# A change to a kernel

A Trainium2 kernel in raw Bass. Each change is traced through the code before it is run; then its result is given, and at the end why.

## The inputs

From the reference program:

~~~python
kernel_name = 'mk_flamingo_gated_d2_seqx_r8_370c61'
~~~

The reference program's inputs, by name, type and shape:

~~~text
x: float32 [64, 64, 128]
ctx_1024: float32 [64, 64, 128]
g_xattn: float32 [2]
g_ffn: float32 [2]
L0_xattn_wq_w: float32 [128, 128]
L0_xattn_wq_b: float32 [128]
L0_xattn_wk_w: float32 [128, 128]
L0_xattn_wk_b: float32 [128]
L0_xattn_wv_w: float32 [128, 128]
L0_xattn_wv_b: float32 [128]
L0_xattn_wo_w: float32 [128, 128]
L0_xattn_wo_b: float32 [128]
L0_ffn_Wg: float32 [128, 8]
L0_ffn_W1: float32 [8, 128, 256]
L0_ffn_W2: float32 [8, 128, 256]
L0_ffn_W3: float32 [8, 256, 128]
L1_xattn_w_sim: float32 [384]
L1_xattn_b_sim: float32 [1]
L1_xattn_W_qv: float32 [512, 128]
L1_xattn_b_qv: float32 [128]
L1_ffn_Wg: float32 [8, 128]
L1_ffn_bg: float32 [8]
L1_ffn_W1: float32 [8, 64, 128]
L1_ffn_W2: float32 [8, 128, 64]
~~~

## The kernel

This version passes the check below. Parts that the changes do not touch are left out, as marked.

~~~python
from contextlib import ExitStack
import numpy as np
import concourse.bass as bass
from concourse import mybir
F32 = mybir.dt.float32
BF16 = mybir.dt.bfloat16
F32R = mybir.dt.float32r
U32 = mybir.dt.uint32
ACT = mybir.ActivationFunctionType
ALU = mybir.AluOpType
AX = mybir.AxisListType.X
P = 128
D = 128
L = 64
NH = 16
DH = D // NH
NG = 4
HG = NH // NG
# ... lines 19 to 22 left out
TOKENS = 64 * L
# ... lines 24 to 28 left out
PACK = 10
# ... lines 30 to 37 left out
CH = TOKENS // P
UA = CH // 2
UH = UA // HALVES
UT = UH + 3
U4 = CH // 4
# ... lines 43 to 50 stand in the diff
    0, 128, 132, 134, 142, 144, 272, 288, 352, 354, 356, 358)
C_N = C_BD + 2 * NB
R_BO, R_BQV, R_BG = 0, 128, 256
R_N = 264
def constants():
# ... lines 56 to 58 left out
    c[p, C_KM + (p % 32) // DH] = 1
# ... lines 60 to 70 left out
    half = PACK // 2
# ... lines 72 to 74 left out
    far = np.zeros((2, P + 4 * P), np.float32)
# ... lines 76 to 81 left out
def flamingo(nc, x, ctx_tok, ctx_t, wq, wk, wv, wo, cols, rows, gates, consts, far,
             f0_wg, f0_w12, f0_w3, wqv, f1_wg, f1_w1, f1_w2, out):
    with ExitStack() as stack:
        def sb(name, shape, dt=F32):
            return stack.enter_context(nc.sbuf_tensor(name, shape, dt))
        def sem(name):
            return stack.enter_context(nc.semaphore(name))
        xs = sb("xs", [P, CH, D])
        ln = sb("ln", [P, CH, 2])
        cst = sb("cst", [P, C_N])
        colv = sb("colv", [P, 6])
        rowv = sb("rowv", [P, R_N])
        rsum = sb("rsum", [P, 2, D])
        rpart = sb("rpart", [P, 3, 2, D], BF16)
        rbias = sb("rbias", [P, 2, D], BF16)
        gate = sb("gate", [P, 5])
        tg = sb("tg", [P, 4])
        bvb = sb("bvb", [P, P])
        farf = sb("farf", [2, 5 * P])
        farb = sb("farb", [2, 5 * P], BF16)
        half = sb("half", [P, 4])
        stat = sb("stat", [P, 2, 4, 6])
        mv = sb("mv", [P, 2, 4, 2])
        ve = sb("ve", [P, 2, 4])
        wq_s, wk_s, wv_s, wo_s = (sb(n, [P, D]) for n in ("wq_s", "wk_s", "wv_s", "wo_s"))
        wv_eo = sb("wv_eo", [P, 2, D])
        bqs = sb("bqs", [P, 1])
        bkm = sb("bkm", [P, HG])
        xn = sb("xn", [P, 2, 4, D])
        cT = sb("cT", [P, 2, 4 * P])
        xT = sb("xT", [P, 2, 4 * P])
        QK = sb("QK", [P, U4, 4 * P])
        QT = QK[:, 0:U4 // 2, :].rearrange("p u (a t) -> p (u a) t", t=2 * P).rearrange("p (s g) t -> p s g t", s=2)
        Kb = QK[:, U4 // 2:U4, :].rearrange("p u (a t) -> p (u a) t", t=2 * P).rearrange("p (s g) t -> p s g t", s=2)
# ... lines 116 to 123 left out
        f0g_s = sb("f0g_s", [P, E])
# ... lines 125 to 209 left out
        def xc(u):
            return (xT[:, 0, :], xT[:, 1, :], PT[:, 2, :], PT[:, 3, :])[u % UG]
# ... lines 212 to 215 left out
        ident = cst[:, C_ID:C_ID + P]
        iota = cst[:, C_IO:C_IO + E]
        bank = [stack.enter_context(nc.psum_tensor(f"bank{i}", [P, 512], F32)) for i in range(8)]
# ... lines 219 to 226 stand in the diff
        zeroed = sem("zeroed")
# ... lines 228 to 235 stand in the diff
                names[name] = sem(name)
            return names[name]
        START_AT_ONE = {
# ... lines 239 to 245 stand in the diff
                eng.sem_inc(S(name), 1)
        block = stack.enter_context(nc.Block())
        x_v = x.rearrange("(t p) c -> p t c", p=P)
        out_v = out.rearrange("(t p) c -> p t c", p=P)
        ctx_v = ctx_tok.rearrange("(t p) c -> p t c", p=P)
# ... lines 251 to 257 stand in the diff
            with eng.Fori(0, turns) as i:
                for s in range(2):
                    body(i * 2 + (first + s), s, ahead)
            for u in range(first + 2 * turns, units):
# ... lines 262 to 267 stand in the diff
            with eng.Fori(0, (behind - loop) // 2) as i:
                for k in range(2):
                    it(i * 2 + (loop + k), (loop + k) % 2)
            for u in range(behind, end):
                it(u, u % 2)
        def wait(eng, semaphore, value):
            if not isinstance(value, int) or value > 0:
                eng.wait_ge(semaphore, value)
        def blocks(eng, step, first, last):
            with eng.Fori(0, last - first) as i:
                for q in range(TURN):
# ... lines 279 to 295 stand in the diff
            sp.dma_start(f1g_s[:], f1_wg).then_inc(ld_f1, 16)
            sp.dma_start(f1w1_s[:], f1_w1).then_inc(ld_f1, 16)
            sp.dma_start(f1w2_s[:], f1_w2).then_inc(ld_f1, 16)
            def half_sent(h):
                sp.wait_ge(zeroed, 16 * E * HALVES)
                sp.wait_ge(S("tails"), 16 * E * (h + 1))
                sp.wait_ge(S("table"), h + 1)
                for i in range(2):
                    sp.wait_ge(sent_s[i], 32 * UH * (h + 1))
            def first_of(t):
                return sp.value_load(table[0:1, 1, t:t + 1], min_val=0, max_val=HALVES * ROWS - P)
            def b_load(t, r):
                sp.dma_start(xb[:, t % 4, :], sent[bass.ds(r, P), :]).then_inc(ld_b[t % 4], 16)
            def c_tokens(u):
                sp.wait_ge(S("a_s"), NG * UA)
                sp.dma_start(QK[:, u, :].rearrange("p (c d) -> p c d", d=D), ctx_v[:, 4 * u:4 * u + 4, :]).then_inc(ld_cC, 16)
            def c_columns(u):
                sp.wait_ge(S("a_pt"), NG * UA)
                sp.dma_start(ctxT[:, u, :], ctx_t[:, 4 * P * u:4 * P * (u + 1)]).then_inc(ld_cC, 16)
            for u in range(UA - 2):
                sp.wait_ge(S("a_v"), u + 1)
                sp.dma_start(cT[:, u % 2, 0:2 * P], ctx_t[:, 2 * P * (u + 2):2 * P * (u + 3)]).then_inc(ld_cT[u % 2], 16)
                if u == 1:
                    sp.wait_ge(fill, 11)
                    for h in range(HALVES):
                        for e in range(E):
                            r = h * ROWS + E * REGION + P * e
                            sp.dma_start(sent[r:r + P, :], zero[:]).then_inc(zeroed, 16)
# ... lines 324 to 327 left out
            for t in range(4, NB):
# ... lines 329 to 331 left out
                sp.wait_ge(S("b_xt"), t - 3)
# ... lines 333 to 335 left out
                if 10 <= t < 10 + 4 * U4 and t % 4 == 2:
                    c_columns((t - 10) // 4)
                if 10 <= t < 10 + 4 * U4 and t % 4 == 0:
                    c_tokens((t - 10) // 4)
            with sp.Fori(0, U4, 1) as u:
                sp.wait_ge(S("d_x"), 1 + u * 4 + 4)
                sp.dma_start(out_v[:, bass.ds(u * 4, 4), :], xs[:, bass.ds(u * 4, 4), :]).then_inc(S("stored"), 16)
            sp.wait_ge(S("stored"), 16 * U4)
        @block.gpsimd
        def _(pool):
            start_at_one(pool, "gpsimd")
            for c, value in enumerate((EPS, 1.0, -0.5, float(np.e))):
                nc.gpsimd.memset(half[:, c:c + 1], value).then_inc(fill, 1)
            nc.gpsimd.memset(rbias[:], 0.0).then_inc(fill, 1)
            nc.gpsimd.memset(wv_eo[:], 0.0).then_inc(fill, 1)
            nc.gpsimd.memset(zero[:], 0.0).then_inc(fill, 1)
            nc.gpsimd.memset(onb[:], 1.0).then_inc(fill, 1)
# ... lines 353 to 359 stand in the diff
                h = k % 2
                nc.gpsimd.tensor_tensor(ve[:, h, 0:n], mv[:, h, 0:n, 1], half[:, 0:1].to_broadcast([P, n]), ALU.add).then_inc(S(f"ve{k // 3}"), 1)
                pool.wait_ge(S(f"ve{k // 3}"), stats_units[k] + u + 1)
                nc.gpsimd.tensor_copy(ln[:, bass.ds(u * n, n), 0], mv[:, h, 0:n, 0])
                nc.gpsimd.tensor_tensor(ln[:, bass.ds(u * n, n), 1], ve[:, h, 0:n], half[:, 2:3].to_broadcast([P, n]), ALU.pow).then_inc(S(f"ln{k}"), 1)
            def second_weight(k, u, n):
                pool.wait_ge(S("dif"), gated[k] + u + 1)
                nc.gpsimd.tensor_tensor(pe2[:, 0:n], half[:, 3:4].to_broadcast([P, n]), dif[:, 0:n], ALU.pow).then_inc(S("second"), 1)
            def send(u, s, behind=None):
                wait_alone(pool, S("r_row"), u + 1)
                rows = xr_end if isinstance(u, int) and u == UA - 1 else xr[:, s]
                for k in range(2):
                    for c in range(2):
                        if behind:
                            pool.wait_ge(S("b_xt"), behind[2 * k + c])
                        nc.gpsimd.indirect_dma_start(sent, bass.IndirectOffsetOnAxis(ap=rowu[:, s, 2 * k + c:2 * k + c + 1], axis=0),
                                                     rows[:, c, :], None).then_inc(sent_s[s], 16)
            def fetch(u, columns, *behind):
# ... lines 378 to 383 left out
                for i, j in enumerate(columns):
                    if u < UG:
                        pool.wait_ge(S("b_xt"), NBH + 5 + 35 * (8 * u + j) // 32)
                    else:
# ... lines 388 to 394 stand in the diff
                pool.wait_ge(S("w12_h"), e + 1)
                nc.gpsimd.tensor_tensor(f0w12_l[:, bass.ds(e, 1), :], f0w12_s[:, bass.ds(e, 1), :], f0w12_h[:, bass.ds(e, 1), :],
                                        ALU.subtract).then_inc(S("w12_l"), 1)
# ... lines 398 to 408 left out
            with pool.Fori(0, E // 2) as i:
# ... lines 410 to 440 left out
            def low_part(u):
                pool.wait_ge(S("d_xhs"), u + 1)
                nc.gpsimd.tensor_tensor(xTl[:, u % 2, :], xT[:, u % 2, :], xTh[:, u % 2, :], ALU.subtract).then_inc(S("d_xls"), 1)
# ... lines 444 to 478 left out
            for u in range(UG, U4):
                low_part(u)
                second_weight(3, u, 4)
                if u < U4 - 2:
                    rstd(3, u + 2, 4)
# ... lines 484 to 506 stand in the diff
            def a_pts(u, g):
                a.wait_ge(S("a_pt"), u * 4 + (g + 1))
                if g == 0:
                    a.wait_ge(S("a_pv"), 1 + u)
                nc.scalar.activation(PT[:, g, :], bank[6 + g % 2][:], ACT.Copy).then_inc(S("a_pts"), 1)
# ... lines 512 to 519 stand in the diff
            def it_a(u, s):
                if not isinstance(u, int):
                    a.wait_ge(ld_f0, 32)
                    nc.scalar.activation(f0w12_h[:, bass.ds(u - 3, 1), :], f0w12_s[:, bass.ds(u - 3, 1), :], ACT.Copy).then_inc(S("w12_h"), 1)
                if has(u):
                    a_pts(u, 0)
# ... lines 526 to 532 stand in the diff
                if has(u):
                    a_pts(u, 2)
                    a_pts(u, 3)
# ... lines 536 to 542 stand in the diff
                    a_exp(u + 1, 1 - s, 3)
            pipelined(a, it_a, -3, 3, UT, UA)
# ... lines 545 to 563 left out
            def c_xts(u):
                a.wait_ge(S("c_xt"), u + 1)
                wait(a, S("c_y"), u - 3)
                nc.scalar.activation(xc(u), bank[5][:], ACT.Copy).then_inc(S("c_xts"), 1)
            def c_e3(u):
                a.wait_ge(S("c_xt"), u + 1)
                nc.scalar.activation(e3[:], bank[5][:], ACT.Identity, bias=colv[:, W2S:W2S + 1],
                                     scale=colv[:, W3S:W3S + 1]).then_inc(S("c_e3"), 1)
            def c_exp(u, s):
                a.wait_ge(S("c_nmx"), u + 1)
                for k in range(4):
                    last = nc.scalar.activation(Pc[:, s, k, :], bank[S_BANK[u // UG]][:, P * k:P * (k + 1)], ACT.Exp,
                                                bias=nmx[:, k:k + 1], accum_out=sm[:, s, k:k + 1])
# ... lines 577 to 591 left out
            def d_xts(u):
                a.wait_ge(S("d_xt"), u + 1)
                nc.scalar.activation(xT[:, u % 2, :], bank[5][:], ACT.Copy).then_inc(S("d_xts"), 1)
# ... lines 595 to 614 left out
            for t in range(NB + 3):
# ... lines 616 to 624 left out
                if t == 8:
                    a.wait_ge(ld_f1, 48)
# ... lines 627 to 641 left out
            def d_gelu(u, k):
                a.wait_ge(S("d_h"), u * 4 + (k + 1))
                wait(a, S("d_hgg"), u * 4 + k)
                nc.scalar.activation(hg[:, k % 2, :], bank[(S_BANK[u // UG], 2)[k % 2]][:], ACT.Gelu).then_inc(S("d_gelu"), 1)
            def d_hts(u, k):
                a.wait_ge(S("d_ht"), 1 + u * 4 + (k + 1))
                wait(a, S("d_y"), u * 4 + k)
# ... lines 649 to 678 left out
        def _(v):
            start_at_one(v, "vector")
            def sums(k, u, n):
                wait_alone(v, S(f"mv{k}"), 1 + u * n)
                if k:
                    wait_alone(v, S(WRITTEN[k]), 1 + (u + 1) * WRITES[k])
                for c in range(n):
                    nc.vector.bn_stats(stat[:, k % 2, c, :], xs[:, u * n + c, :]).then_inc(S(f"bn{k // 3}"), 1)
            def moments(k, u, n):
                wait_alone(v, S(f"ln{k}"), 1 + u)
                wait_alone(v, S(f"bn{k // 3}"), CH * (k % 3) + u * n + n)
                for c in range(n):
                    nc.vector.bn_aggr(mv[:, k % 2, c, :], stat[:, k % 2, c, :]).then_inc(S(f"mv{k}"), 1)
# ... lines 692 to 694 left out
            def norm(u, n, dst, signal, k=0):
                if k:
                    v.wait_ge(S(f"ln{k}"), 2 + u)
                for c in range(n):
                    last = nc.vector.tensor_scalar(dst[:, c, :], xs[:, u * n + c, :], ln[:, u * n + c, 0:1],
                                                   ln[:, u * n + c, 1:2], ALU.subtract, ALU.mult)
                last.then_inc(S(signal), 1)
# ... lines 702 to 718 stand in the diff
                                             cst[:, C_VM:C_VM + 2].unsqueeze(1).unsqueeze(1).to_broadcast([P, 4, NH // 2, 2]))
            last.then_inc(prep, 1)
# ... lines 721 to 727 stand in the diff
            nc.vector.tensor_scalar(rowv[:, R_BO:R_BO + D], rowv[:, R_BO:R_BO + D], tg[:, 0:1], None, ALU.mult).then_inc(prep, 1)
            for e in range(2):
                last = nc.vector.tensor_copy(wv_eo[:, e, :].rearrange("p (h e d) -> p h e d", e=2, d=DH)[:, :, e, :],
                                             wv_s[:].rearrange("p (h e d) -> p h e d", e=2, d=DH)[:, :, e, :])
# ... lines 732 to 746 stand in the diff
            def a_vs(u, s):
                v.wait_ge(S("a_v"), u + 1)
# ... lines 749 to 755 left out
            def a_sub(u, s, g):
                v.wait_ge(S("a_max"), u * 4 + (g + 1))
                nc.vector.tensor_tensor(Pr[:, s, g, :].rearrange("p (m k) -> p m k", k=L), scores(g),
                                        mx[:, g, :].unsqueeze(2).to_broadcast([P, 8, L]), ALU.subtract).then_inc(S("a_sub"), 1)
# ... lines 760 to 762 left out
            def a_nrm(u):
                v.wait_ge(S("a_rec"), u + 1)
                o = bank[5][:, 0:NH * 18].rearrange("p (m c) -> p m c", c=18)
                nc.vector.tensor_tensor(att[:].rearrange("p (m e d) -> p m e d", e=2, d=DH),
                                        o[:, :, 0:16].rearrange("p m (e d) -> p m e d", e=2),
                                        rec[:].unsqueeze(3).to_broadcast([P, NH, 2, DH]), ALU.mult).then_inc(S("a_nrm"), 1)
            def a_x(u):
                v.wait_ge(S("a_y"), u + 1)
                xu = xs[:, bass.ds(u * 2, 2), :] if not isinstance(u, int) else xs[:, 2 * u:2 * u + 2, :]
                nc.vector.tensor_tensor(xu, bank[2][:, 2 * P:4 * P].rearrange("p (c d) -> p c d", d=D), xu, ALU.add).then_inc(S("a_x"), 1)
            def logits(k, u, n, scores):
                v.wait_ge(S("lgp"), gated[k] + u + 1)
                if k == 3:
                    nc.vector.tensor_tensor(lg[:, 0:n, :], scores, rowv[:, R_BG:R_BG + E].unsqueeze(1).to_broadcast([P, n, E]),
                                            ALU.add).then_inc(S("lgs"), 1)
# ... lines 778 to 783 left out
            def experts(k, u, n):
                v.wait_ge(S("top"), gated[k] * 2 + u * n + n)
                nc.vector.tensor_tensor(dif[:, 0:n], top[:, 0:n, 1], top[:, 0:n, 0], ALU.subtract).then_inc(S("dif"), 1)
# ... lines 787 to 791 left out
            def one_hot(k, u, n):
                v.wait_ge(S("idf"), gated[k] + u + 1)
                for h in range(2):
                    nc.vector.tensor_tensor(oh[:, h, 0:n, :], iota.unsqueeze(1).to_broadcast([P, n, E]),
                                            idf[:, 0:n, h:h + 1].to_broadcast([P, n, E]), ALU.is_equal).then_inc(S("oh"), 1)
            def denominator(k, u, n):
                v.wait_ge(S("second"), gated[k] + u + 1)
                nc.vector.tensor_scalar(den[:, 0:n], pe2[:, 0:n], 1.0, None, ALU.add).then_inc(S("den"), 1)
# ... lines 800 to 802 left out
            def first_weight(k, u, n, g, factor, w1):
                v.wait_ge(S("den"), gated[k] * 2 + u * 2 + 2)
                nc.vector.tensor_scalar(w1, den[:, 0:n], tg[:, g:g + 1], factor, ALU.mult, ALU.mult).then_inc(S("w"), 1)
            def second_weight(k, u, n, w1, w2):
                v.wait_ge(S("w"), gated[k] * 2 + u * 2 + 1)
                nc.vector.tensor_tensor(w2, w1, pe2[:, 0:n], ALU.mult).then_inc(S("w"), 1)
# ... lines 809 to 812 left out
            def r_mask(w):
                v.wait_ge(S("oh"), w * 2 + 2)
                nc.vector.tensor_tensor(chosen[:], oh[:, 0, 0:2, :], oh[:, 1, 0:2, :], ALU.add).then_inc(S("r_m"), 1)
            def r_pos(w):
# ... lines 817 to 820 left out
                nc.vector.tensor_tensor(pos[:], bank[3][:, RK:RK + 2 * E].rearrange("p (c e) -> p c e", e=E),
                                        run[:].unsqueeze(1).to_broadcast([P, 2, E]), ALU.add).then_inc(S("r_pos"), 1)
            def r_own(w):
                v.wait_ge(S("r_pos"), w + 1)
                nc.vector.tensor_tensor(ohp[:], oh[:, :, 0:2, :], pos[:].unsqueeze(1).to_broadcast([P, 2, 2, E]), ALU.mult).then_inc(S("r_ohp"), 1)
# ... lines 826 to 841 left out
            def t_count(h):
# ... lines 843 to 846 left out
                if h == 0:
                    v.wait_ge(S("tail"), 1)
                    nc.vector.tensor_copy(run[:], cst[:, C_RG + E:C_RG + 2 * E]).then_inc(S("r_new"), 1)
# ... lines 850 to 877 left out
            def t_first(h):
# ... lines 879 to 883 left out
                nc.vector.scalar_tensor_tensor(first_row[:, h:h + 1], ej[:], float(REGION), cn[:], ALU.mult, ALU.add).then_inc(S("t_col"), 1)
# ... lines 885 to 902 left out
            def back_shift(h):
                stepped()
                then(nc.vector.tensor_tensor(eqd[:], eqd[:], shift[:, h, :].unsqueeze(1).to_broadcast([P, 4 * UH, E]), ALU.mult))
            def back_row(h):
                stepped()
                then(nc.vector.tensor_reduce(bkf[:], eqd[:], AX, ALU.add))
                stepped()
                nc.vector.tensor_tensor(half_of(back, h), half_of(kept_row, h), bkf[:], ALU.add).then_inc(S("back"), 1)
            def kept_weight(w, k):
                return kept_w[:, bass.ds(w, 1), 2 * k:2 * k + 2].rearrange("p a c -> p (a c)")
            def it_a(u, s):
                if isinstance(u, int) and u == UT:
                    t_count(0)
                if isinstance(u, int) and u == UT + 1:
                    t_read(0)
                if has(u - 3):
                    r_pos(u - 3)
                    denominator(1, u - 3, 2)
                    r_own(u - 3)
# ... lines 922 to 934 stand in the diff
                if has(u - 2):
                    r_ln(u - 2, s)
# ... lines 937 to 940 left out
                if isinstance(u, int) and u == UT:
# ... lines 942 to 944 left out
                if isinstance(u, int) and u == UT:
# ... lines 946 to 948 left out
                if isinstance(u, int) and u == UT:
# ... lines 950 to 964 left out
                if isinstance(u, int) and u == UT:
# ... lines 966 to 977 left out
                    experts(1, u - 2, 2)
                if has(u - 1):
# ... lines 980 to 985 stand in the diff
                    r_mask(u - 2)
# ... lines 987 to 993 stand in the diff
                    v.wait_ge(S("b_xts"), t + 1)
                    nc.vector.tensor_tensor(xbl[:, k, :], bank[4][:, 0:P], xbh[:, k, :], ALU.subtract).then_inc(S("b_xls"), 1)
                if first >= 1 and last >= -1:
# ... lines 997 to 999 left out
                    nc.vector.tensor_tensor(act[:, 1 - k, :], sil[:, 1 - k, :], bank[1 - k][:, HID:2 * HID], ALU.mult).then_inc(S("b_act"), 1)
# ... lines 1001 to 1038 left out
            def c_nmx(u):
                v.wait_ge(S("c_rmx"), u + 1)
                nc.vector.tensor_scalar(nmx[:], rmx[:], -1.0, None, ALU.mult).then_inc(S("c_nmx"), 1)
                nc.vector.tensor_scalar(mcol[:], rmx[:], gate[:, 4:5], None, ALU.add).then_inc(S("c_mcol"), 1)
# ... lines 1043 to 1047 left out
            def c_bsub(u):
                v.wait_ge(S("c_bm"), u + 1)
                nc.vector.tensor_tensor(brow[:], maxima(u), bm[:].unsqueeze(2).to_broadcast([4, 2, L]), ALU.subtract).then_inc(S("c_bsub"), 1)
            def c_bs(u):
                v.wait_ge(S("c_bexp"), u + 1)
                nc.vector.tensor_reduce(bs[:], brow[:], AX, ALU.add).then_inc(S("c_bs"), 1)
# ... lines 1054 to 1056 left out
            def c_wrow(u):
                v.wait_ge(S("c_bs"), u * 2 + 2)
                nc.vector.tensor_tensor(wrow[:].rearrange("p (b l) -> p b l", l=L), brow[:],
                                        br[:].unsqueeze(2).to_broadcast([4, 2, L]), ALU.mult).then_inc(S("c_wrow"), 1)
            def c_wbd(u):
                v.wait_ge(S("c_wt"), u + 1)
                nc.vector.tensor_tensor(wbd[:], bank[OWN_BANK[u // UG]][:, 4:8].unsqueeze(2).to_broadcast([P, 4, 2]),
                                        cst[:, C_BI:C_BI + 2].unsqueeze(1).to_broadcast([P, 4, 2]), ALU.mult).then_inc(S("c_wbd"), 1)
# ... lines 1065 to 1067 left out
            def c_ehc(u, s):
                v.wait_ge(S("c_hcs"), u + 1)
                nc.vector.tensor_tensor(ehc[:, s, :].rearrange("p (b l) -> p b l", l=L),
                                        xc(u).rearrange("p (b l) -> p b l", l=L),
                                        hc[:].unsqueeze(2).to_broadcast([P, 8, L]), ALU.mult).then_inc(S("c_ehc"), 1)
# ... lines 1073 to 1335 left out
            for end in (UG, U4):
# ... lines 1337 to 1340 left out
                norm(first + 1, 4, xn[:, 1], "d_ln", 3)
# ... lines 1342 to 1350 left out
                    it_d(u, end)
        @block.tensor
# ... lines 1353 to 1360 stand in the diff
                last.then_inc(S(done), 1)
# ... lines 1362 to 1370 stand in the diff
                for b in range(4):
                    for e in range(2):
                        last = mm(bank[5][L * e:L * (e + 1), P * b:P * (b + 1)], cT[:, s, L * b:L * (b + 1)],
                                  wv_eo[:, e, :], start=True, stop=True)
                last.then_inc(S("a_v"), 1)
# ... lines 1376 to 1386 stand in the diff
                        t = P * p + L * b
                        last = mm(bank[g % 2][L * b:L * (b + 1), 256 * p:256 * (p + 1)], QT[:, s, g, t:t + L],
                                  Kb[:, s, :, t:t + L], start=True, stop=True)
                last.then_inc(S("a_s"), 1)
            def a_pt(u, s, g):
                pe.wait_ge(S("a_exp"), u * 4 + (g + 1))
                wait(pe, S("a_pts"), u * 4 + g)
                transposes("a_pt", bank[6 + g % 2], lambda c: Pr[:, s, g, P * c:P * (c + 1)], 4)
            def a_pv(u, s, g):
# ... lines 1396 to 1398 left out
                for p in range(2):
                    for h in range(2):
                        for b in range(2):
                            m = (p * 8 + 2 * g + h) * 18
                            c = P * (2 * p + h) + L * b
                            last = mm(bank[5][L * b:L * (b + 1), m:m + 18], PT[:, g, c:c + L],
# ... lines 1405 to 1420 left out
            def r_x(w, s):
                pe.wait_ge(S("r_ln"), w + 1)
                pe.wait_ge(S("r_run"), w + 1)
                rows = xr_end if isinstance(w, int) and w == UA - 1 else xr[:, s]
                transposes("r_xt", bank[3], lambda c: rows[:, c, :], 2)
            def r_lg(w):
                pe.wait_ge(S("r_xts"), w + 1)
                for c in range(2):
                    last = mm(bank[3][:, 2 * P + E * c:2 * P + E * (c + 1)], xT[:, 1, P * c:P * (c + 1)], f0g_s[:], start=True, stop=True)
                last.then_inc(S("lgp"), 1)
            def r_rank(w):
                pe.wait_ge(S("r_m"), w + 1)
                of = [bank[3][:, RK + E * c:RK + E * (c + 1)] for c in range(3)]
                mm(of[0], upb[:], chosen[:, 0, :], start=True, stop=True)
                mm(of[1], onb[:], chosen[:, 0, :], start=True, stop=False)
                mm(of[1], upb[:], chosen[:, 1, :], start=False, stop=True)
                mm(of[2], onb[:], chosen[:, 0, :], start=True, stop=False)
                mm(of[2], onb[:], chosen[:, 1, :], start=False, stop=True).then_inc(S("r_rank"), 1)
            def t_row(h):
                n = NW if h == 0 else NB - NW
                pe.wait_ge(S("t_col"), h + 1)
                mm(bank[3][0:1, TB:TB + NBH], first_row[:, h:h + 1], cst[:, C_ID + h * NBH:C_ID + (h + 1) * NBH], start=True, stop=True)
                for k in range(2):
# ... lines 1444 to 1457 stand in the diff
                    a_v(u, s)
                if has(u + 1):
# ... lines 1460 to 1466 stand in the diff
                if has(u - 2):
                    r_x(u - 2, s)
                if has(u):
# ... lines 1470 to 1477 stand in the diff
                    a_y(u - 1)
                if has(u - 2):
                    r_lg(u - 2)
                if has(u + 1):
                    a_s(u + 1, 1 - s, 3)
                if has(u):
                    a_pv(u, s, 0)
                    a_pv(u, s, 1)
                    a_pv(u, s, 2)
                    a_pv(u, s, 3)
                if isinstance(u, int) and u == UT:
                    pe.wait_ge(S("lgs"), u - 1)
                    t_row(0)
            pipelined(pe, it_a, -3, 3, UT, UA)
            pe.wait_ge(S("table"), 1)
            pe.wait_ge(ld_f0, 32)
# ... lines 1494 to 1505 left out
            def b_step(t):
# ... lines 1507 to 1513 left out
                if first >= 1 and last >= -1:
# ... lines 1515 to 1519 left out
                    mm(bank[1 - k][:], xbl[:, 1 - k, :], high, start=False, stop=True).then_inc(S("b_hg"), 1)
# ... lines 1521 to 1731 left out
def kernel(**inputs):
# ... lines 1733 to 1735 left out
    consts, far = constants()
# ... lines 1737 to 1766 left out
~~~

## The check

Each version is built for the chip and then run in the instruction-level simulator with its race detector on. The run must end, and the outputs must be finite and agree with the reference within bounds. A version can fail by a data race, a semaphore race, a deadlock, NaN or inf, wrong values, a read of memory that it has not written, or a refusal by the build. The simulator fills memory that was never written with NaN and refuses most reads of bytes that still belong to an earlier tile. The race detector takes semaphore waits and drains, with what follows from them, as order. Queue order serves between TensorE's matmuls and transposes, except in the row-tile case below; on another engine it does not order a compute instruction's write after an earlier compute instruction's read, whatever the distance. It also counts as data races, when nothing orders them, two engines on one PSUM bank and 32-partition quadrant, reads included; two matmuls from different row tiles of one tiling mode into one bank and quadrant; and two Pool instructions in which different Q7 cores both read or both write the same 16 partitions, the cores being counted from each operand's start partition. A wait on an engine's compute instruction covers its earlier compute instructions. Most reads of SBUF or PSUM bytes last written under another tensor's name are refused, padding included.

## Change 1, to the kernel above

~~~diff
--- before.py
+++ after.py
@@ -43,8 +43,8 @@
 UG = U4 // HALVES
 S_BANK, OWN_BANK = (7, 3), (3, 7)
 LG_FIRST = 2
-X_FIRST = (0, 4, 12, 20, CH)
-stats_units = {0: 0, 1: U4, 2: U4 + UA, 3: 0}
+X_FIRST = (0, 2, 4, 12, CH)
+stats_units = {0: 1, 1: U4 + 1, 2: U4 + UA + 1, 3: 0}
 gated = {1: 0, 3: UA}
 BQ, BK, BV, W1S, W2S, W3S = range(6)
 C_ID, C_KM, C_VM, C_IO, C_BI, C_UP, C_RG, C_TR, C_P, C_RW, C_MK, C_BD = (
@@ -219,8 +219,8 @@
         sent = nc.dram_tensor("sent", (HALVES * ROWS, D), F32, kind="Internal").ap()
         done = [nc.dram_tensor(f"done{h}", (NBH * P, D), F32, kind="Internal").ap() for h in range(HALVES)]
         ld_x = [sem(f"ld_x{i}") for i in range(4)]
-        ld_small, ld_attn, ld_f0g, ld_f0, ld_c, ld_f1 = (
-            sem(n) for n in ("ld_small", "ld_attn", "ld_f0g", "ld_f0", "ld_c", "ld_f1"))
+        ld_first, ld_small, ld_attn, ld_f0, ld_c, ld_f1 = (
+            sem(n) for n in ("ld_first", "ld_small", "ld_attn", "ld_f0", "ld_c", "ld_f1"))
         ld_cT = [sem(f"ld_cT{i}") for i in range(2)]
         ld_cC = sem("ld_cC")
         sent_s = [sem(f"sent{i}") for i in range(2)]
@@ -228,8 +228,7 @@
         ld_b = [sem(f"ld_b{i}") for i in range(4)]
         st_b = [sem(f"st_b{i}") for i in range(4)]
         back_s = [sem(f"back{i}") for i in range(3)]
-        fill, prep, prep_pe, prep_act, prep_b0 = (
-            sem(n) for n in ("fill", "prep", "prep_pe", "prep_act", "prep_b0"))
+        fill, prep, prep_pe, prep_act = (sem(n) for n in ("fill", "prep", "prep_pe", "prep_act"))
         names = {}
         def S(name):
             if name not in names:
@@ -239,7 +238,7 @@
             "vector": ("a_x", "a_nrm", "c_x", "c_sum", "d_hgg", "d_x", "mv0", "mv1", "mv2", "mv3"),
             "scalar": ("a_pts", "d_gelu", "d_hts"),
             "tensor": ("a_pv", "d_ht", "d_y"),
-            "gpsimd": ("ln0", "ln1", "ln2", "ln3"),
+            "gpsimd": ("ln1", "ln2", "ln3"),
         }
         def start_at_one(eng, which):
             for name in START_AT_ONE[which]:
@@ -251,7 +250,7 @@
         def wait_alone(eng, semaphore, value):
             if not isinstance(value, int):
                 eng.compute_val(value)
-            eng.wait_ge(ld_small, 80)
+            eng.wait_ge(ld_small, 64)
             eng.wait_ge(semaphore, value)
         def skewed(eng, units, first, ahead, body):
             turns = (units - first - ahead) // 2
@@ -262,6 +261,8 @@
                 body(u, (u - first) % 2, units - 1 - u)
         def has(u, units=UA):
             return not isinstance(u, int) or 0 <= u < units
+        def begun(u):
+            return isinstance(u, int) and u <= -2
         def pipelined(eng, it, first, loop, behind, end):
             for u in range(first, loop):
                 it(u, u % 2)
@@ -279,17 +280,22 @@
                     step(i * TURN + (TURN * first + q), q, TURN, 4)
         @block.sync
         def _(sp):
-            sp.dma_start(xs[:, 0:4, :], x_v[:, 0:4, :]).then_inc(ld_x[0], 16)
-            sp.dma_start(cst[:], consts).then_inc(ld_small, 16)
-            sp.dma_start(colv[:], cols).then_inc(ld_small, 16)
-            sp.dma_start(rowv[:], rows.partition_broadcast(P)).then_inc(ld_small, 16)
-            sp.dma_start(gate[:], gates.partition_broadcast(P)).then_inc(ld_small, 16)
-            sp.dma_start(farf[:], far).then_inc(ld_small, 16)
-            for s in range(2):
-                sp.dma_start(cT[:, s, 0:2 * P], ctx_t[:, 2 * P * s:2 * P * (s + 1)]).then_inc(ld_cT[s], 16)
-            for i in range(1, 4):
+            def x_load(i):
                 some = slice(X_FIRST[i], X_FIRST[i + 1])
                 sp.dma_start(xs[:, some, :], x_v[:, some, :]).then_inc(ld_x[i], 16)
+            def first_columns(s):
+                sp.dma_start(cT[:, s, 0:2 * P], ctx_t[:, 2 * P * s:2 * P * (s + 1)]).then_inc(ld_cT[s], 16)
+            x_load(0)
+            sp.dma_start(cst[:], consts).then_inc(ld_first, 16)
+            first_columns(0)
+            x_load(1)
+            first_columns(1)
+            sp.dma_start(gate[:], gates.partition_broadcast(P)).then_inc(ld_small, 16)
+            x_load(2)
+            sp.dma_start(rowv[:], rows.partition_broadcast(P)).then_inc(ld_small, 16)
+            sp.dma_start(farf[:], far).then_inc(ld_small, 16)
+            sp.dma_start(f0g_s[:], f0_wg).then_inc(ld_small, 16)
+            x_load(3)
             sp.dma_start(f0w12_s[:], f0_w12).then_inc(ld_f0, 16)
             sp.dma_start(f0w3_s[:], f0_w3).then_inc(ld_f0, 16)
             sp.dma_start(wqv_s[:], wqv).then_inc(ld_c, 16)
@@ -353,7 +359,6 @@
             nc.gpsimd.memset(chosen[:], 0.0).then_inc(fill, 1)
             nc.gpsimd.memset(QK[:, 0:U4 // 2, :], 0.0).then_inc(fill, 1)
             nc.gpsimd.memset(w1c[:], 0.0).then_inc(fill, 1)
-            pool.dma_start(f0g_s[:], f0_wg).then_inc(ld_f0g, 16)
             pool.wait_ge(fill, 11)
             def rstd(k, u, n):
                 pool.wait_ge(S(f"mv{k}"), 1 + u * n + n)
@@ -388,7 +393,13 @@
                         pool.wait_ge(S(behind[i][0]), behind[i][1])
                     nc.gpsimd.indirect_dma_start(yg[:, s, j, :], None, done[u // (U4 // HALVES)],
                                                  bass.IndirectOffsetOnAxis(ap=gidx[:, s, j:j + 1], axis=0)).then_inc(back_s[s], 16)
-            with pool.Fori(0, U4) as u:
+            for i in range(2):
+                two = slice(2 * i, 2 * i + 2)
+                pool.wait_ge(S("mv0"), 1 + 2 * i + 2)
+                nc.gpsimd.tensor_tensor(ve[:, 0, two], mv[:, 0, two, 1], half[:, 0:1].to_broadcast([P, 2]), ALU.add).then_inc(S("ve0"), 1)
+                pool.wait_ge(S("ve0"), i + 1)
+                nc.gpsimd.tensor_tensor(ln[:, two, 1], ve[:, 0, two], half[:, 2:3].to_broadcast([P, 2]), ALU.pow).then_inc(S("ln0"), 1)
+            with pool.Fori(1, U4) as u:
                 rstd(0, u, 4)
             rstd(1, 0, 2)
             def w12_low(e):
@@ -484,23 +495,36 @@
         @block.scalar
         def _(a):
             start_at_one(a, "scalar")
-            for w_s, w in ((wq_s, wq), (wk_s, wk), (wv_s, wv), (wo_s, wo)):
-                a.dma_start(w_s[:], w).then_inc(ld_attn, 16)
-            a.wait_ge(ld_small, 80)
-            nc.scalar.activation(tg[:], gate[:, 0:4], ACT.Tanh).then_inc(prep_act, 1)
+            a.dma_start(colv[:], cols).then_inc(ld_first, 16)
+            for w_s, w, signal in ((wk_s, wk, ld_first), (wq_s, wq, ld_first), (wv_s, wv, ld_attn), (wo_s, wo, ld_attn)):
+                a.dma_start(w_s[:], w).then_inc(signal, 16)
+            a.wait_ge(ld_first, 64)
             nc.scalar.activation(bqs[:], colv[:, BQ:BQ + 1], ACT.Copy, scale=float(DH) ** -0.5).then_inc(prep_act, 1)
             def a_xts(u):
                 a.wait_ge(S("a_xt"), u + 1)
                 nc.scalar.activation(xT[:, 0, 0:2 * P], bank[4][:, 0:2 * P], ACT.Copy).then_inc(S("a_xts"), 1)
+            def a_qs(s, g):
+                rows_g = slice(32 * g, 32 * (g + 1))
+                return nc.scalar.activation(QT[rows_g, s, g, :], bank[4][rows_g, 0:2 * P], ACT.Identity, bias=bqs[rows_g], scale=float(DH) ** -0.5)
+            def a_ks(s):
+                for j in range(HG):
+                    last = nc.scalar.activation(Kb[:, s, j, :], bank[4][:, 2 * P:4 * P], ACT.Identity,
+                                                bias=bkm[:, j:j + 1], scale=cst[:, C_KM + j:C_KM + j + 1])
+                return last
             def a_qks(u, s):
                 a.wait_ge(S("a_qk"), u + 1)
                 for g in range(NG):
-                    rows_g = slice(32 * g, 32 * (g + 1))
-                    nc.scalar.activation(QT[rows_g, s, g, :], bank[4][rows_g, 0:2 * P], ACT.Identity, bias=bqs[rows_g], scale=float(DH) ** -0.5)
-                for j in range(HG):
-                    last = nc.scalar.activation(Kb[:, s, j, :], bank[4][:, 2 * P:4 * P], ACT.Identity,
-                                                bias=bkm[:, j:j + 1], scale=cst[:, C_KM + j:C_KM + j + 1])
-                last.then_inc(S("a_qks"), 1)
+                    a_qs(s, g)
+                a_ks(s).then_inc(S("a_qks"), 1)
+            def first_keys():
+                a.wait_ge(prep_pe, 1)
+                a.wait_ge(prep, 1)
+                a_ks(0)
+            def first_queries():
+                a.wait_ge(S("a_qk"), 1)
+                a.wait_ge(fill, 11)
+                for g in range(NG):
+                    a_qs(0, g).then_inc(prep_act, 1)
             def a_exp(u, s, g):
                 a.wait_ge(S("a_sub"), u * 4 + (g + 1))
                 nc.scalar.activation(Pr[:, s, g, :], Pr[:, s, g, :], ACT.Exp).then_inc(S("a_exp"), 1)
@@ -512,8 +536,11 @@
             def a_ats(u):
                 a.wait_ge(S("a_at"), u + 1)
                 nc.scalar.activation(attT[:], bank[2][:, 0:2 * P], ACT.Copy).then_inc(S("a_ats"), 1)
-            a.wait_ge(prep, 3)
-            a.wait_ge(fill, 11)
+            first_keys()
+            a_xts(0)
+            first_queries()
+            a.wait_ge(ld_small, 64)
+            nc.scalar.activation(tg[:], gate[:, 0:4], ACT.Tanh).then_inc(prep_act, 1)
             def r_xts(v):
                 a.wait_ge(S("r_xt"), v + 1)
                 nc.scalar.activation(xT[:, 1, 0:2 * P], bank[3][:, 0:2 * P], ACT.Copy).then_inc(S("r_xts"), 1)
@@ -526,7 +553,7 @@
                     a_pts(u, 1)
                 if has(u - 1):
                     a_ats(u - 1)
-                if has(u + 2):
+                if has(u + 2) and not begun(u):
                     a_xts(u + 2)
                 if has(u - 2):
                     r_xts(u - 2)
@@ -536,7 +563,7 @@
                 if has(u + 1):
                     a_exp(u + 1, 1 - s, 0)
                     a_exp(u + 1, 1 - s, 1)
-                if has(u + 2):
+                if has(u + 2) and not begun(u):
                     a_qks(u + 2, s)
                 if has(u + 1):
                     a_exp(u + 1, 1 - s, 2)
@@ -702,17 +729,28 @@
             def first_stats(u):
                 v.wait_ge(ld_x[sum(4 * u >= t for t in X_FIRST[1:])], 16)
                 stats(0, u, 4)
-            def first_group():
-                v.wait_ge(ld_x[0], 16)
-                for c in range(4):
+            def first_tiles(i):
+                v.wait_ge(ld_x[i], 16)
+                for c in range(2 * i, 2 * i + 2):
                     nc.vector.bn_stats(stat[:, 0, c, :], xs[:, c, :]).then_inc(S("bn0"), 1)
-                v.wait_ge(S("bn0"), 4)
-                for c in range(4):
+                v.wait_ge(S("bn0"), 2 * i + 2)
+                for c in range(2 * i, 2 * i + 2):
                     nc.vector.bn_aggr(mv[:, 0, c, :], stat[:, 0, c, :]).then_inc(S("mv0"), 1)
-            first_group()
-            v.wait_ge(ld_small, 80)
-            v.wait_ge(prep_act, 2)
+            def first_norm(i):
+                v.wait_ge(S("mv0"), 1 + 2 * i + 2)
+                v.wait_ge(S("ln0"), i + 1)
+                for c in range(2):
+                    t = 2 * i + c
+                    last = nc.vector.tensor_scalar(xn[:, i, c, :], xs[:, t, :], mv[:, 0, t, 0:1], ln[:, t, 1:2], ALU.subtract, ALU.mult)
+                last.then_inc(S("a_ln"), 1)
+            first_tiles(0)
+            v.wait_ge(ld_first, 64)
             nc.vector.tensor_scalar(bkm[:], cst[:, C_KM:C_KM + HG], colv[:, BK:BK + 1], None, ALU.mult).then_inc(prep, 1)
+            first_tiles(1)
+            first_norm(0)
+            first_norm(1)
+            v.wait_ge(ld_small, 64)
+            v.wait_ge(prep_act, NG + 2)
             nc.vector.tensor_scalar(rsum[:, 1, :], rowv[:, R_BQV:R_BQV + D], tg[:, 1:2], None, ALU.mult).then_inc(prep, 1)
             for s in range(2):
                 last = nc.vector.tensor_copy(Vb[:, s, :, :, 16:18],
@@ -721,7 +759,7 @@
             nc.vector.tensor_copy(farb[:], farf[:]).then_inc(prep, 1)
             nc.vector.tensor_copy(upb[:], cst[:, C_UP:C_UP + P]).then_inc(S("r_prep"), 1)
             nc.vector.tensor_copy(run[:], cst[:, C_RG:C_RG + E]).then_inc(S("r_run"), 1)
-            v.wait_ge(ld_attn, 64)
+            v.wait_ge(ld_attn, 32)
             v.wait_ge(fill, 11)
             nc.vector.tensor_copy(bvb[:], colv[:, BV:BV + 1].to_broadcast([P, P]))
             nc.vector.tensor_scalar(wo_s[:], wo_s[:], tg[:, 0:1], None, ALU.mult).then_inc(prep, 1)
@@ -732,15 +770,15 @@
             last.then_inc(prep, 1)
             nc.vector.tensor_copy(w1c[:].rearrange("p c m -> p (c m)")[:, 0:16:5], colv[:, W1S:W1S + 1].to_broadcast([P, 4])).then_inc(prep, 1)
             def split_biases():
-                v.wait_ge(prep_pe, 1)
-                nc.vector.tensor_tensor(rsum[:, 0, :], bank[7][:, 0:D], rowv[:, R_BO:R_BO + D], ALU.add).then_inc(prep_b0, 1)
-                v.wait_ge(prep_b0, 1)
+                v.wait_ge(prep_pe, 2)
+                nc.vector.tensor_tensor(rsum[:, 0, :], bank[7][:, 0:D], rowv[:, R_BO:R_BO + D], ALU.add).then_inc(S("rpart"), 1)
+                v.wait_ge(S("rpart"), 1)
                 for k in range(3):
                     nc.vector.tensor_copy(rpart[:, k], rsum[:]).then_inc(S("rpart"), 1)
-                    v.wait_ge(S("rpart"), 2 * k + 1)
+                    v.wait_ge(S("rpart"), 2 * k + 2)
                     if k < 2:
                         nc.vector.tensor_tensor(rsum[:], rsum[:], rpart[:, k], ALU.subtract).then_inc(S("rpart"), 1)
-                        v.wait_ge(S("rpart"), 2 * k + 2)
+                        v.wait_ge(S("rpart"), 2 * k + 3)
                 for k in range(3):
                     last = nc.vector.tensor_copy(rbias[32 * k:32 * k + 1], rpart[32 * k:32 * k + 1, k])
                 last.then_inc(S("rbias"), 1)
@@ -922,13 +960,11 @@
                     r_sum(u - 3)
                     inverse(1, u - 3, 2)
                     r_keep(u - 3, 1 - s)
-                if has(u + 3):
+                if has(u + 3) and not begun(u):
                     wait(v, S("a_xt"), u + 2)
                     if isinstance(u, int):
                         v.wait_ge(S("ln0"), 2 + (u + 3) // 2)
                     norm(u + 3, 2, xn[:, 1 - s], "a_ln")
-                if isinstance(u, int) and u == -3:
-                    split_biases()
                 if isinstance(u, int) and -2 <= u < 2:
                     for group in ((1,), (2, 3), (4, 5), (6, 7))[u + 2]:
                         first_stats(group)
@@ -980,6 +1016,8 @@
                     moments(1, u - 1, 2)
                 if has(u + 1):
                     a_sub(u + 1, 1 - s, 3)
+                if isinstance(u, int) and u == -1:
+                    split_biases()
                 if has(u - 2):
                     as_float(1, u - 2, 2)
                     one_hot(1, u - 2, 2)
@@ -987,7 +1025,8 @@
                 if has(u):
                     a_rec(u)
                     a_nrm(u)
-            pipelined(v, it_a, -3, 3, UT, UA)
+            for u in range(-3, UA):
+                it_a(u, u % 2)
             def b_step(t, q, first, last):
                 k = q % 2
                 if last >= 0:
@@ -1353,8 +1392,6 @@
         def _(pe):
             start_at_one(pe, "tensor")
             mm = nc.tensor.matmul
-            pe.wait_ge(prep, 7)
-            mm(bank[7][:, 0:D], bvb[:], wo_s[:], start=True, stop=True).then_inc(prep_pe, 1)
             def transposes(done, dst, src, n):
                 for c in range(n):
                     last = nc.tensor.transpose(dst[:, P * c:P * (c + 1)], src(c), ident)
@@ -1362,9 +1399,19 @@
             def unread(b, n):
                 for _ in range(n):
                     mm(bank[b][:], onb[:], rbias[:, 1:2, :].to_broadcast([P, 4, D]), start=True, stop=True)
+            def output_bias():
+                pe.wait_ge(prep, 7)
+                mm(bank[7][:, 0:D], bvb[:], wo_s[:], start=True, stop=True).then_inc(prep_pe, 1)
+            def a_k(s):
+                return mm(bank[4][:, 2 * P:4 * P], wk_s[:], cT[:, s, 0:2 * P], start=True, stop=True)
+            def a_q():
+                return mm(bank[4][:, 0:2 * P], wq_s[:], xT[:, 0, 0:2 * P], start=True, stop=True)
             def a_xt(u, s):
                 pe.wait_ge(S("a_ln"), u + 1)
-                wait(pe, S("a_qks"), u)
+                if isinstance(u, int) and u == 1:
+                    pe.wait_ge(prep_act, NG + 1)
+                else:
+                    wait(pe, S("a_qks"), u - 1)
                 transposes("a_xt", bank[4], lambda c: xn[:, s, c, :], 2)
             def a_v(u, s):
                 pe.wait_ge(S("a_nrm"), 1 + u)
@@ -1376,11 +1423,13 @@
             def a_qk(u, s):
                 pe.wait_ge(S("a_xts"), u + 1)
                 pe.wait_ge(ld_cT[s], (u - s) * 8 + 16)
-                mm(bank[4][:, 0:2 * P], wq_s[:], xT[:, 0, 0:2 * P], start=True, stop=True)
-                mm(bank[4][:, 2 * P:4 * P], wk_s[:], cT[:, s, 0:2 * P], start=True, stop=True).then_inc(S("a_qk"), 1)
+                a_q()
+                a_k(s).then_inc(S("a_qk"), 1)
             def a_s(u, s, g):
-                if g == 0:
-                    pe.wait_ge(S("a_qks"), u + 1)
+                if isinstance(u, int) and u == 0:
+                    pe.wait_ge(prep_act, g + 2)
+                elif g == 0:
+                    pe.wait_ge(S("a_qks"), u)
                 wait(pe, S("a_sub"), u * 4 + (g - 1))
                 for p in range(2):
                     for b in range(2):
@@ -1444,14 +1493,28 @@
                     w = C_BD + k * NB + h * NW
                     last = mm(bank[3][0:1, TB + NBH + n * k:TB + NBH + n * (k + 1)], en[:, h:h + 1], cst[:, w:w + n], start=True, stop=True)
                 last.then_inc(S("t_row"), 1)
-            pe.wait_ge(S("r_prep"), 1)
-            pe.wait_ge(ld_f0g, 16)
+            pe.wait_ge(fill, 8)
+            unread(6, 8)
+            pe.wait_ge(ld_first, 64)
+            pe.wait_ge(ld_cT[0], 16)
+            a_k(0).then_inc(prep_pe, 1)
+            unread(6, 2)
+            a_xt(0, 0)
+            unread(6, 2)
+            pe.wait_ge(S("a_xts"), 1)
+            a_q().then_inc(S("a_qk"), 1)
+            unread(6, 3)
             def it_a(u, s):
                 if has(u):
                     a_pt(u, s, 0)
                     a_pt(u, s, 1)
                 if isinstance(u, int) and u == UT + 1:
                     pe.wait_ge(S("table"), 1)
+                if isinstance(u, int) and u == 0:
+                    pe.wait_ge(prep, 7)
+                if isinstance(u, int) and u == 2:
+                    pe.wait_ge(S("r_prep"), 1)
+                    pe.wait_ge(ld_small, 64)
                 if has(u - 3):
                     r_rank(u - 3)
                 if has(u):
@@ -1460,7 +1523,7 @@
                     a_s(u + 1, 1 - s, 0)
                 if has(u - 1):
                     a_at(u - 1)
-                if has(u + 2):
+                if has(u + 2) and not begun(u):
                     a_xt(u + 2, s)
                 if has(u + 1):
                     a_s(u + 1, 1 - s, 1)
@@ -1470,8 +1533,10 @@
                     a_pt(u, s, 2)
                 if has(u + 1):
                     a_s(u + 1, 1 - s, 2)
-                if has(u + 2):
+                if has(u + 2) and not begun(u):
                     a_qk(u + 2, s)
+                if isinstance(u, int) and u == -1:
+                    output_bias()
                 if has(u):
                     a_pt(u, s, 3)
                 if has(u - 1):
~~~

### Trace

1. Hunks in order.
- X_FIRST becomes (0,2,4,12,CH). `stats_units` is shifted by one.
- `ld_first` replaces `ld_f0g`, and `prep_b0` goes.
- `ln0` loses its initial one, `ld_small` falls from 80 to 64, and `begun` is added.
- The SP loads are reordered, and f0g_s moves from Pool to SP.
- Pool computes ve/ln for tiles 0-1 and 2-3 apart, then runs `Fori(1, U4)`.
- ACT gets colv/wk/wq on `ld_first`, plus `first_keys` and `first_queries`; both read bank 4 and write Kb/QT slot 0.
- Vector gets `first_tiles` and `first_norm`. `split_biases` moves to u == -1, and its loop is unrolled.
- PE gets `output_bias` (bank 7), `a_k`, `a_q` and `unread` on bank 6. `a_xt` and `a_s` get new waits.

2. DMA counts. `ld_first` collects cst (SP), colv, wk and wq (ACT), which is 4 x 16 = 64, the value waited for. `ld_small` collects gate, rowv, farf and f0g_s, again 64. `ld_attn` keeps wv and wo, 32, matching `v.wait_ge(ld_attn, 32)`. Every wait asks for the full sum, so no partial count can stand in for a load.

3. Statistics counts. Is the Pool chain consistent? `ve0` reaches 2 after two half groups. Trip u = 1 of `rstd(0, ...)` then waits for stats_units[0] + 1 + 1 = 3, which its own add supplies. `ln0` is 2 after the halves, the same as the old one plus one, so `moments(0, 1)` waiting for 2 is met and the last trip ends on the old total. Column 0 of ln for tiles 0-3 is now unwritten. Its reader, `norm(u + 3, ...)` at u = -3 and -2, is skipped by `begun`, and `first_norm` takes the mean from mv. This is consistent.

4. mv reuse. `first_norm` reads mv[:, 0] on Vector and `moments(0, 1)` overwrites it. `moments` first waits for bn0 = 8, signalled by Vector's own bn_stats issued after the norms. A wait on a compute instruction covers that engine's earlier compute instructions, so the overwrite is ordered.

5. `unread(6, 8)` before anything else. `fill` at 8 covers half (4), rbias, wv_eo, zero and onb, so its operands are written. Vector later writes rbias in `split_biases` after `prep_pe` 2, which follows the unreads on PE. Bank 6 has no other user yet.

6. Liveness of the start.
- PE: `a_k(0)` takes prep_pe to 1.
- ACT: `first_keys` needs prep_pe 1 and prep 1 (bkm). `a_xts(0)` needs a_xt, and `first_queries` needs a_qk 1 and fill 11.
- prep_act goes to 1 (bqs), 5 (four queries) and 6 (tanh), and Vector waits for NG + 2 = 6.
- prep reaches 7 at wv_eo, and `output_bias` waits for 7.
- Vector's `split_biases` waits for prep_pe 2 at u = -1, after `a_sub(0, 3)`, which PE can feed.

No cycle appears in the printed lines.

7. Bank 4 at the start: who is ordered with whom? PE runs `a_k(0).then_inc(prep_pe, 1)`, writing bank[4] columns 256-511. ACT then runs `a_ks(0)`: HG = 4 activations reading `bank[4][:, 2 * P:4 * P]` over all 128 partitions, with no increment attached. PE meanwhile continues with `unread(6, 2)` and `a_xt(0, 0)`. The latter waits for `S("a_ln")` at 1, and `wait(pe, S("a_qks"), u - 1)` with u = 0 has value -1, so `wait` emits nothing. It then transposes into `bank[4]` columns 0-255.

8. Can a_ln = 1 imply that `a_ks(0)` is finished? a_ln comes from `first_norm(0)` on Vector. The waits before that are ld_x[0], ld_x[1], bn0, mv0, ld_first and ln0. ln0 comes from Pool, whose waits are fill, mv0 and ve0. ld_first reflects DMAs that ACT issued before its keys. None of them descends from the key activations. `a_xts(0)`, which would cover them, comes after the transposes. So the ACT reads and the PE transpose writes of bank 4, all quadrants, are unordered. The columns are disjoint, but the Trainium skill's PSUM page says disjoint columns of one bank and quadrant still collide between two engines. This is a data race on a PSUM bank.

9. `a_q()` into bank 4 waits for a_xts 1, which is ACT work after the keys, so that one is ordered. `a_xt(1)` waits for prep_act 5, after all four queries, and is ordered too.

10. Bank 7 after the move of `split_biases`. `output_bias` writes bank 7 at PE u = -1, and Vector reads `bank[7][:, 0:D]` after `a_sub(0, 3)`. At u = 0 PE runs `a_pt(0, s, 1)`, which writes bank[6 + 1] = bank 7. Its waits are a_exp 2 and a_pts 1. a_exp 2 descends only from a_sub(0, 1), before the Vector read; a_pts 1 is the initial one. In between, `a_s(0, 3)` waits for a_sub 2, also earlier. The printed lines thus let PE overwrite bank 7 before or during the bias read: a second race, with the bias sum itself at stake.

11. Other places. For u = 1, `a_s` waits for a_qks 1, the first produced by `a_qks(1, ...)`, consistent with unit 0 not incrementing it. `rpart` waits of 1, 2k+2 and 2k+3 match the extra increment. New operands such as `mv[:, 0, t, 0:1]` are fp32 SBUF columns, legal for Vector.

12. Weighing. Counts, liveness and the written-before-read checks hold. The earliest fault is step 7: key activations reading bank 4 against the first transposes writing it, with no chain of waits between them on any schedule. The bank 7 pair follows. The forecast is a report of a data race.

Verdict before the run: it fails with a data race (chance of passing: 4 in 100).

### Result

The version failed with a data race.

~~~text
PsumBankConflict: PSUM bank conflict (core 0): PE WRITE(bank4) and the earlier Activation READ(bank4) both use PSUM bank 4, partitions 0-31, and nothing orders them: the earlier instruction is Activation instruction #7 and engine PE is only synchronized with Activation instructions through #0.
Prior Instruction I-2369 : ACT Activation wait:S[prep]>=1 out=[dt.float32@QK_set+2048:[[4096, 128], [1, 256]]] in=[dt.float32@bank4_set+256:[[512, 128], [1, 256]], dt.float32@bkm_set:[[4, 128], [1, 1]], dt.float32@cst_set+128:[[518, 128], [1, 1]], 0] func=ActivationFunctionType.Identity 
Current Instruction I-7239 :  PE Matmult wait:S[a_ln]>=1 out=[dt.float32@bank4_set:[[512, 128], [1, 128]]] in=[dt.float32@cst_set:[[518, 128], [1, 128]], dt.float32@xn_set:[[1024, 128], [1, 128]]] start_tensor_calc=True stop_tensor_calc=True is_transpose=True tile_size=(128, 128) tile_position=(0, 0) 
~~~

## Trying a fix

Steps 7 and 8 found it: Activation I-2369 is a key activation of `first_keys`, PE I-7239 the first transpose of `a_xt(0, 0)`, both on bank 4. PE must wait for the last key activation. Step 10's bank 7 pair needs PE to wait for the bias read.

~~~diff
--- before.py
+++ after.py
@@ -520,5 +520,5 @@
                 a.wait_ge(prep_pe, 1)
                 a.wait_ge(prep, 1)
-                a_ks(0)
+                a_ks(0).then_inc(S("a_k0"), 1)
             def first_queries():
                 a.wait_ge(S("a_qk"), 1)
@@ -1500,4 +1500,5 @@
             a_k(0).then_inc(prep_pe, 1)
             unread(6, 2)
+            pe.wait_ge(S("a_k0"), 1)
             a_xt(0, 0)
             unread(6, 2)
@@ -1508,4 +1509,6 @@
                 if has(u):
                     a_pt(u, s, 0)
+                    if isinstance(u, int) and u == 0:
+                        pe.wait_ge(S("rpart"), 1)
                     a_pt(u, s, 1)
                 if isinstance(u, int) and u == UT + 1:
~~~

`a_k0` covers all four key reads, and the keys need only `a_k(0)` and `bkm`, so no cycle arises. `rpart` at 1 covers the bank 7 read; Vector reaches it after `a_sub(0, 3)` and `output_bias`, both fed by PE at u == -1. Later `rpart` increments follow the counted one. Existing counts stay, and one semaphore is added where the change had dropped one on balance. Left-out readers of the moved loads remain the main risk. Chance of passing: 83 in 100.

The patched version passed the check.

The run confirms that the build and the check accept the patched version; it was not run on a chip. The patch cures the bank 4 fault. The `rpart` wait closes step 10's pair by the printed lines, but no run tested either alone. "Need only" leaves out the loads: ACT also waits for `ld_first` at 64. No load counted there waits for PE, so there is still no cycle.

## Why change 1 failed

The rule is that two engines on one PSUM bank and 32-partition quadrant need an order, reads included, even at disjoint columns. The check states it for the bank and quadrant, and the Trainium skill's PSUM page adds the disjoint columns. Before the change, `a_qk` computed the keys after `a_xts`, and `a_xt` waited for `a_qks` at `u`.

On a chip. A run would be harmed if the accesses overlap: the page gives `PSUM_COLLISION` and wrong reads. That overlap is not run.

The trace in hindsight. The forecast was right. Steps 7 and 8 decided it: the -1 wait and the `a_ln` chain name the very pair in the message. One slip: step 1, "`stats_units` is shifted by one", holds for entries 0, 1 and 2, while entry 3 stays 0; nothing depends on it. The loop that step 1 calls unrolled is Vector's `it_a` loop, not one inside `split_biases`. Step 4 rests partly on the left-out body of `stats`. Step 10's bank 7 fault stands on the printed lines but was never reported, as the check stopped earlier and the patched version already waits for `rpart` 1 before `a_pt(0, s, 1)`. The first result settles the bank 4 question only; the liveness reading in step 6 gains support from the patched version, which ran to the end with the same start order and two more waits.

To carry over. When a prologue pulls a matmul ahead into a PSUM bank that later work shares, check that accesses by different engines to the same bank and 32-partition quadrant are ordered, directly or through a chain of waits, reads and disjoint columns included, and evaluate guards such as `wait(pe, S("a_qks"), u - 1)` at the first unit.
